# A change to a kernel

A Trainium2 kernel in Tile for eight cores. Each change is traced through the code before it is run; then its result is given, and at the end why.

## The inputs

From the reference program:

~~~python
kernel_name = 'mk_adj_ffn_d1_adj_r2_e00a68'
~~~

The reference program's inputs, by name, type and shape, before any split over the cores:

~~~text
x: bfloat16 [10000, 128]
adj: bfloat16 [10000, 10000]
L0_gnn_item_feat: bfloat16 [10000, 128]
L0_gnn_W_item: bfloat16 [128, 128]
L0_gnn_b_item: bfloat16 [128]
L0_gnn_W_user: bfloat16 [128, 128]
L0_gnn_b_user: bfloat16 [128]
L0_ffn_gate_w: bfloat16 [128, 8]
L0_ffn_gate_b: bfloat16 [8]
L0_ffn_w1: bfloat16 [8, 128, 512]
L0_ffn_b1: bfloat16 [8, 512]
L0_ffn_w2: bfloat16 [8, 512, 128]
L0_ffn_b2: bfloat16 [8, 128]
~~~

## The kernel

This version passes the check below. Lines that stand in the diff are not repeated here, as marked.

~~~python
import concourse.bass as bass
from concourse import mybir
DT = mybir.dt
ACTF = mybir.ActivationFunctionType
OP = mybir.AluOpType
AX = mybir.AxisListType
ET = mybir.EngineType
BF, F32, U32, I32 = DT.bfloat16, DT.float32, DT.uint32, DT.int32
N, D, F, E = 10000, 128, 512, 8
CAP = 1563
Q = 2496
NB = 39
REM = N - 4 * Q
NCH = 10
# ... lines 15 to 21 stand in the diff
    return (1024 * k, 128) if k < 9 else (9216, 98)
def kernel(tc, ins, outs):
    nc = tc.nc
    adj = ins["adj"]
    feat = ins["L0_gnn_item_feat"]
    x = ins["x"]
    out = outs[0]
    pid = nc.sync.snap(nc.sync.partition_id())
    base128 = nc.sync.snap(pid * 128)
    base98 = nc.sync.snap(pid * 98)
    def row_slice(k, lo=0, n=None):
        b, r = rows_of(k)
        return bass.ds((base128 if k < 9 else base98) + (b + lo), r if n is None else n)
# ... lines 35 to 61 stand in the diff
            k, p = divmod(i, NP)
            t = natp.tile([128, 4, PB * 64], BF, name="nat")
            nats[i] = t
            if k == 9:
                nc.gpsimd.memset(t[:, 3].bitcast(U32), 0)
            for a in range(4):
                cols = slice(a * Q + p * PB * 64, a * Q + (p + 1) * PB * 64)
                P = slice(32 * a, 32 * a + 32)
                if k < 9:
                    nc.sync.dma_start(
                        out=t[P], in_=adj[row_slice(k), cols].rearrange("(g s) c -> s g c", s=32)
                    )
                else:
                    nc.sync.dma_start(
# ... lines 76 to 113 stand in the diff
            es = slice(4 * h, 4 * h + 4)
            nc.sync.dma_start(out=w1[:, es], in_=ins["L0_ffn_w1"][es].rearrange("e d f -> d e f"))
            nc.sync.dma_start(
                out=w2[:, es].rearrange("p e c d -> p e (c d)"),
                in_=ins["L0_ffn_w2"][es].rearrange("e (p c) d -> p e (c d)", c=4),
            )
        onesf = cp.tile([128, 128], F32, name="onesf")
        nc.gpsimd.memset(onesf[:], 1.0)
        idf = cp.tile([128, 128], F32, name="idf")
# ... lines 123 to 143 stand in the diff
        xsT = cp.tile([128, 1024], BF, name="xsT")
        nc.gpsimd.memset(xsT[:], 0.0)
# ... lines 146 to 158 stand in the diff
            if flip[0]:
# ... lines 160 to 204 stand in the diff
            st = wp.tile([128, 6], F32, name="st")
            nc.vector.bn_stats(st[:], src)
            mv = wp.tile([128, 2], F32, name="mv", bufs=4)
            nc.vector.bn_aggr(mv[:], st[:])
            rs = wp.tile([128, 1], F32, name="rs", bufs=4)
# ... lines 210 to 321 stand in the diff
            slot = wp.tile([128, 4], F32, name="slot")
# ... lines 323 to 329 stand in the diff
            nc.vector.tensor_scalar(slot[:, 0:nt], slot[:, 0:nt], -1.0, None, op0=OP.add)
# ... lines 331 to 365 stand in the diff
                if c == 0:
                    hids[e] = wp.tile([128, 4, 512], BF, name="hid")
                p1 = f1p.tile([128, 512], F32, name="f1")
                nc.tensor.matmul(
                    p1[:].shape_from_register(wreg[e]), lhsT=w1[:, e, c::4],
                    rhs=xsE[:, e].shape_from_register(wreg[e]), start=True, stop=True,
                )
                nc.scalar.activation(
                    hids[e][:, c].shape_from_register(areg[e]), p1[:].shape_from_register(areg[e]),
                    ACTF.Relu, bias=b1[:, e, c : c + 1],
                )
            def ff2(e, c):
                if c == 0:
                    pys[e] = yp.tile([128, 512], F32, name="y")
                nc.tensor.matmul(
                    pys[e][:].shape_from_register(wreg[e]), lhsT=w2[:, e, c],
                    rhs=hids[e][:, c].shape_from_register(wreg[e]), start=(c == 0), stop=(c == 3),
                )
                if c == 3:
                    nc.scalar.activation(
                        xsE[:, e].shape_from_register(areg[e]),
                        pys[e][:].shape_from_register(areg[e]), ACTF.Identity, bias=b2T[:, e : e + 1],
                    )
                    ceng.tensor_copy(ysT[:, bass.ds(base[e], 512)], xsE[:, e])
            for e in range(E + 1):
                for c in range(4):
                    if e < E:
# ... lines 393 to 523 stand in the diff
~~~

## The check

Each version is built for the chip and then run in the instruction-level simulator with its race detector on. The run must end, and the outputs must be finite and agree with the reference within bounds. A version can fail by a data race, a semaphore race, a deadlock, NaN or inf, wrong values, a read of memory that it has not written, or a refusal by the build. The simulator fills memory that was never written with NaN and refuses most reads of bytes that still belong to an earlier tile. Tile gives a tile its slot at its first write; tiles of one tag take their slots in the order in which the code first writes them, while other ready work may be reordered; a deadlock over slots is found when the kernel is built. The race detector takes semaphore waits and drains, with what follows from them, as order. Queue order serves between TensorE's matmuls and transposes, except in the row-tile case below; on another engine it does not order a compute instruction's write after an earlier compute instruction's read, whatever the distance. It also counts as data races, when nothing orders them, two engines on one PSUM bank and 32-partition quadrant, reads included; two matmuls from different row tiles of one tiling mode into one bank and quadrant; and two Pool instructions in which different Q7 cores both read or both write the same 16 partitions, the cores being counted from each operand's start partition. A wait on an engine's compute instruction covers its earlier compute instructions. Most reads of SBUF or PSUM bytes last written under another tensor's name are refused, padding included.

## Change 1, to the kernel above

~~~diff
--- before.py
+++ after.py
@@ -15,7 +15,10 @@
 NP = 3
 PB = NB // NP
 FMAX = 3.4028234663852886e38
-BATCHES = ((0, 1, 2, 3), (4, 5, 6, 7), (8, 9))
+BATCHES = ((0, 1, 2, 3), (4, 5, 6, 7))
+DENSE = (8, 9)
+NA = 8
+W = 2 * D + 2
 def input_shard_spec():
     return {}
 def rows_of(k):
@@ -35,27 +38,24 @@
     with (
         tc.sbuf_pool(name="const", bufs=1) as cp,
         tc.sbuf_pool(name="nat", bufs=7) as natp,
-        tc.sbuf_pool(name="tt", bufs=4) as ttp,
+        tc.sbuf_pool(name="tt", bufs=3) as ttp,
         tc.sbuf_pool(name="work", bufs=2) as wp,
         tc.psum_pool(name="acc", bufs=2) as accp,
-        tc.psum_pool(name="f1", bufs=3) as f1p,
+        tc.psum_pool(name="f1", bufs=2) as f1p,
         tc.psum_pool(name="y", bufs=1) as yp,
+        tc.psum_pool(name="yd", bufs=1) as ydp,
         tc.psum_pool(name="tp", bufs=2) as tpp,
         tc.manual_schedule(engines={ET.PE, ET.DVE, ET.Activation, ET.SP}),
     ):
-        wi = cp.tile([128, 128], BF, name="wi")
-        wu = cp.tile([128, 128], BF, name="wu")
-        bi = cp.tile([1, 4, 128], BF, name="bi")
-        frem = cp.tile([REM, 128], BF, name="frem")
-        nc.scalar.dma_start(out=wi[:], in_=ins["L0_gnn_W_item"][:, :])
-        fn = cp.tile([128, NB, 2, D], BF, name="fn", tag="big")
+        fn = cp.tile([128, NB, W], BF, name="fn")
+        nc.gpsimd.memset(fn[:, :, 0:1], 1.0)
+        nc.gpsimd.memset(fn[:, :, W - 1 : W], 1.0)
         def load_f(i):
             b0, b1 = i * PB, (i + 1) * PB
             for a in range(4):
                 src = feat[a * Q : (a + 1) * Q, :].rearrange("(b q e) k -> q b (e k)", q=32, e=2)
                 (nc.scalar if a % 2 else nc.sync).dma_start(
-                    out=fn[32 * a : 32 * a + 32, b0:b1].rearrange("q b e k -> q b (e k)"),
-                    in_=src[:, b0:b1],
+                    out=fn[32 * a : 32 * a + 32, b0:b1, 1 : W - 1], in_=src[:, b0:b1]
                 )
         nats = {}
         def load_nat(i):
@@ -76,38 +76,47 @@
                         out=t[P, 0:3], in_=adj[row_slice(k, 0, 96), cols].rearrange("(g s) c -> s g c", s=32)
                     )
                     nc.sync.dma_start(out=t[32 * a : 32 * a + 2, 3], in_=adj[row_slice(k, 96, 2), cols])
-        load_f(0)
-        load_f(1)
-        load_f(2)
-        load_nat(0)
         xin = cp.tile([128, NCH, D], BF, name="xin")
         rem = cp.tile([128, NCH, REM], BF, name="rem")
         nc.gpsimd.memset(xin[:, 9], 0.0)
         nc.gpsimd.memset(rem[:, 9], 0.0)
+        wi = cp.tile([128, 128], BF, name="wi")
+        wu = cp.tile([128, 128], BF, name="wu")
+        frem = cp.tile([REM, W // 2 + 1], BF, name="frem")
+        nc.gpsimd.memset(frem[:], 0.0)
+        nc.gpsimd.memset(frem[:, 0:1], 1.0)
+        nc.gpsimd.dma_start(out=frem[:, 1 : D + 1], in_=feat[4 * Q : N, :])
+        nc.gpsimd.dma_start(out=wu[:], in_=ins["L0_gnn_W_user"][:, :])
+        nc.gpsimd.dma_start(out=wi[:], in_=ins["L0_gnn_W_item"][:, :])
+        load_nat(0)
+        load_f(0)
+        nc.sync.dma_start(
+            out=rem[:, 0:9],
+            in_=adj[0:9216, 4 * Q : N].rearrange("(k c p) d -> (c p) k d", c=8, p=128)[bass.ds(base128, 128)],
+        )
         nc.sync.dma_start(
             out=xin[:, 0:9],
             in_=x[0:9216, :].rearrange("(k c p) d -> (c p) k d", c=8, p=128)[bass.ds(base128, 128)],
         )
+        load_nat(1)
+        load_f(1)
+        load_nat(2)
+        load_f(2)
         nc.sync.dma_start(out=xin[:98, 9], in_=x[row_slice(9), :])
-        nc.sync.dma_start(
-            out=rem[:, 0:9],
-            in_=adj[0:9216, 4 * Q : N].rearrange("(k c p) d -> (c p) k d", c=8, p=128)[bass.ds(base128, 128)],
-        )
         nc.sync.dma_start(out=rem[:98, 9], in_=adj[row_slice(9), 4 * Q : N])
-        nc.gpsimd.dma_start(out=wu[:], in_=ins["L0_gnn_W_user"][:, :])
-        for i in range(4):
-            nc.gpsimd.dma_start(out=bi[:, i], in_=ins["L0_gnn_b_item"][:].unsqueeze(0))
-        nc.gpsimd.dma_start(out=frem[:], in_=feat[4 * Q : N, :])
-        bu_h = cp.tile([128, 1], BF, name="bu_h")
-        nc.gpsimd.dma_start(out=bu_h[:], in_=ins["L0_gnn_b_user"][:].unsqueeze(1))
+        bias3_h = cp.tile([3, D], BF, name="bias3_h")
+        nc.gpsimd.dma_start(out=bias3_h[0:2], in_=ins["L0_gnn_b_item"][:].partition_broadcast(2))
+        nc.gpsimd.dma_start(out=bias3_h[2:3], in_=ins["L0_gnn_b_user"][:].unsqueeze(0))
         gw_h = cp.tile([128, E], BF, name="gw_h")
         nc.gpsimd.dma_start(out=gw_h[:], in_=ins["L0_ffn_gate_w"][:, :])
-        gb_h = cp.tile([128, E], BF, name="gb_h")
-        nc.gpsimd.dma_start(out=gb_h[:], in_=ins["L0_ffn_gate_b"][:].partition_broadcast(128))
+        gb_h = cp.tile([1, E], BF, name="gb_h")
+        nc.gpsimd.dma_start(out=gb_h[:], in_=ins["L0_ffn_gate_b"][:].unsqueeze(0))
         b1_h = cp.tile([128, E, 4], BF, name="b1_h")
         nc.gpsimd.dma_start(out=b1_h[:], in_=ins["L0_ffn_b1"].rearrange("e (p c) -> p e c", c=4))
         b2_h = cp.tile([E, D], BF, name="b2_h")
         nc.gpsimd.dma_start(out=b2_h[:], in_=ins["L0_ffn_b2"][:, :])
+        b2r = cp.tile([1, E, D], BF, name="b2r")
+        nc.gpsimd.dma_start(out=b2r[:].rearrange("p e d -> p (e d)"), in_=ins["L0_ffn_b2"].rearrange("e d -> (e d)").unsqueeze(0))
         w1 = cp.tile([128, E, F], BF, name="w1")
         w2 = cp.tile([128, E, 4, D], BF, name="w2")
         def load_w(h):
@@ -123,21 +132,21 @@
         nc.gpsimd.affine_select(idf[:], onesf[:], pattern=[[1, 128]], compare_op=OP.is_equal, fill=0.0, base=0, channel_multiplier=-1)
         idb = cp.tile([128, 128], BF, name="idb")
         nc.gpsimd.tensor_copy(idb[:], idf[:])
+        mhalf = cp.tile([128, 1], F32, name="mhalf")
+        nc.gpsimd.memset(mhalf[:], -0.5)
         tri = cp.tile([128, 128], BF, name="tri")
         nc.gpsimd.affine_select(tri[:], onesf[:], pattern=[[1, 128]], compare_op=OP.is_ge, fill=0.0, base=0, channel_multiplier=-1)
         oneb = cp.tile([128, 128], BF, name="oneb")
         nc.gpsimd.memset(oneb[:], 1.0)
-        mhalf = cp.tile([128, 1], F32, name="mhalf")
-        nc.gpsimd.memset(mhalf[:], -0.5)
         ioti = cp.tile([128, 512], I32, name="ioti")
         nc.gpsimd.iota(ioti[:], pattern=[[1, 512]], base=0, channel_multiplier=0)
         iot = cp.tile([128, 512], F32, name="iot")
         nc.gpsimd.tensor_copy(iot[:], ioti[:])
-        bu = cp.tile([128, 1], F32, name="bu")
-        nc.gpsimd.tensor_copy(bu[:], bu_h[:])
+        bias3 = cp.tile([3, D], F32, name="bias3")
+        nc.gpsimd.tensor_copy(bias3[:], bias3_h[:])
         gw = cp.tile([128, E], F32, name="gw")
         nc.gpsimd.tensor_copy(gw[:], gw_h[:])
-        gb = cp.tile([128, E], F32, name="gb")
+        gb = cp.tile([1, E], F32, name="gb")
         nc.gpsimd.tensor_copy(gb[:], gb_h[:])
         b1 = cp.tile([128, E, 4], F32, name="b1")
         nc.gpsimd.tensor_copy(b1[:], b1_h[:])
@@ -146,13 +155,32 @@
         xsE = cp.tile([128, E, 512], BF, name="xsE")
         ysT = cp.tile([128, 1024], BF, name="ysT")
         nc.gpsimd.memset(ysT[:], 0.0)
+        rsT = cp.tile([3, 2, 128], F32, name="rsT")
+        nc.gpsimd.memset(rsT[:], 1.0)
+        KE = NA * E
+        eqm = cp.tile([KE, E], F32, name="eqm")
+        nc.gpsimd.memset(eqm[:], 0.0)
+        for k in range(NA):
+            nc.gpsimd.affine_select(eqm[:], eqm[:], pattern=[[-1, E]], compare_op=OP.not_equal, fill=1.0, base=-E * k, channel_multiplier=1)
+        ltm = cp.tile([KE, NA + 1], F32, name="ltm")
+        nc.gpsimd.affine_select(ltm[:], onesf[:KE, : NA + 1], pattern=[[E, NA + 1]], compare_op=OP.is_gt, fill=0.0, base=0, channel_multiplier=-1)
+        eqk = cp.tile([KE, NA + 1], F32, name="eqk")
+        nc.gpsimd.affine_select(eqk[:], onesf[:KE, : NA + 1], pattern=[[E, NA + 1]], compare_op=OP.is_gt, fill=0.0, base=E, channel_multiplier=-1)
+        nc.gpsimd.tensor_tensor(eqk[:], eqk[:], ltm[:], op=OP.subtract)
+        mlt = cp.tile([KE, NA + 1, E], F32, name="mlt")
+        meq = cp.tile([KE, NA + 1, E], F32, name="meq")
+        for dst, src in ((mlt, ltm), (meq, eqk)):
+            nc.gpsimd.tensor_tensor(
+                dst[:], src[:].unsqueeze(2).to_broadcast([KE, NA + 1, E]),
+                eqm[:].unsqueeze(1).to_broadcast([KE, NA + 1, E]), op=OP.mult,
+            )
+        mk = cp.tile([KE, 16], F32, name="mk")
+        nc.gpsimd.memset(mk[:, 0:8], 1.0)
+        nc.gpsimd.memset(mk[:, 8:16], 0.0)
+        ppid = nc.gpsimd.snap(nc.gpsimd.partition_id())
+        mpid = cp.tile([KE, 8], F32, name="mpid")
+        nc.gpsimd.tensor_copy(mpid[:], mk[:, bass.ds(8 - ppid, 8)])
         tr = nc.tensor.transpose
-        wT = cp.tile([128, 2, 128], BF, name="wT")
-        pw = tpp.tile([128, 1024], BF, name="tp")
-        tr(pw[:, 0:128], wi[:], idb[:])
-        nc.scalar.copy(wT[:, 0], pw[:, 0:128])
-        h = cp.tile([128, NB * 2, D], BF, name="h")
-        fnf = fn[:].rearrange("p b e k -> p (b e) k")
         flip = [0]
         def evac(dst, src):
             flip[0] ^= 1
@@ -160,45 +188,18 @@
                 nc.vector.tensor_copy(dst, src)
             else:
                 nc.scalar.copy(dst, src)
-        groups = [(g0, min(4, 2 * NB - g0)) for g0 in range(0, 2 * NB, 4)]
-        fts = {}
-        def h_transpose(j):
-            g0, n = groups[j]
-            pt = f1p.tile([128, 4, 128], BF, name="f1")
-            for i in range(n):
-                tr(pt[:, i], fnf[:, g0 + i], idb[:])
-            ft = wp.tile([128, 4, 128], BF, name="ft", bufs=3)
-            evac(ft[:, :n], pt[:, :n])
-            fts[j] = ft
-        def h_multiply(j):
-            g0, n = groups[j]
-            ph = tpp.tile([128, 4, 128], F32, name="tp")
-            nc.tensor.matmul(ph[:, :n], lhsT=oneb[0:1, :], rhs=bi[:, :n], start=True, stop=False)
-            for i in range(n):
-                nc.tensor.matmul(ph[:, i], lhsT=fts[j][:, i], rhs=wT[:, 0], start=False, stop=(i == n - 1))
-            evac(h[:, g0 : g0 + n], ph[:, :n])
-        h_transpose(0)
-        h_transpose(1)
-        for j in range(len(groups)):
-            if j + 2 < len(groups):
-                h_transpose(j + 2)
-            h_multiply(j)
-        hrem = cp.tile([REM, D], BF, name="hrem")
-        pr = f1p.tile([128, 1024], BF, name="f1")
-        tr(pr[:, :REM], frem[:], idb[:REM, :REM])
-        frT = wp.tile([128, REM], BF, name="frT")
-        nc.scalar.copy(frT[:], pr[:, :REM])
-        ph = tpp.tile([128, 128], F32, name="tp")
-        nc.tensor.matmul(ph[:REM, :], lhsT=oneb[0:1, :REM], rhs=bi[:, 0], start=True, stop=False)
-        nc.tensor.matmul(ph[:REM, :], lhsT=frT[:], rhs=wT[:, 0], start=False, stop=True)
-        nc.scalar.copy(hrem[:], ph[:REM, :])
-        pw = tpp.tile([128, 1024], BF, name="tp")
-        tr(pw[:, 0:128], wu[:], idb[:])
-        nc.scalar.copy(wT[:, 1], pw[:, 0:128])
+        wiT = cp.tile([128, 128], F32, name="wiT")
+        wuT = cp.tile([128, 128], BF, name="wuT")
         b2T = cp.tile([128, E], F32, name="b2T")
-        pw = tpp.tile([128, 1024], BF, name="tp")
-        tr(pw[:, 0:E], b2_h[:], idb[:E, :E])
-        nc.scalar.copy(b2T[:], pw[:, 0:E])
+        def weights_gen():
+            pw = tpp.tile([128, 1024], BF, name="tp")
+            tr(pw[:, 0:128], wi[:], idb[:])
+            tr(pw[:, 128:256], wu[:], idb[:])
+            tr(pw[:, 256 : 256 + E], b2_h[:], idb[:E, :E])
+            nc.scalar.copy(wiT[:], pw[:, 0:128])
+            nc.scalar.copy(wuT[:], pw[:, 128:256])
+            nc.scalar.copy(b2T[:], pw[:, 256 : 256 + E])
+            yield 1
         xhT = cp.tile([128, NCH, 128], BF, name="xhT")
         remT = cp.tile([REM, NCH, 128], BF, name="remT")
         def ln_stats(src):
@@ -210,112 +211,201 @@
             nc.gpsimd.tensor_scalar(rs[:], mv[:, 1:2], 1e-5, None, op0=OP.add)
             nc.gpsimd.tensor_tensor(rs[:], rs[:], mhalf[:], op=OP.pow)
             return mv, rs
-        def ln_apply(dst, src, mv, rs):
-            nc.vector.tensor_scalar(dst, src, mv[:, 0:1], rs[:], op0=OP.subtract, op1=OP.mult)
+        def rem_step(k):
+            pt = tpp.tile([128, 1024], BF, name="tp")
+            tr(pt[:REM, 128:256], rem[:, k], idb[:])
+            nc.scalar.copy(remT[:, k], pt[:REM, 128:256])
         def prep_gen(k):
             mv, rs = ln_stats(xin[:, k])
-            yield
+            yield 2
             xh = wp.tile([128, D], BF, name="xh")
-            ln_apply(xh[:], xin[:, k], mv, rs)
-            yield
+            nc.gpsimd.tensor_scalar(xh[:], xin[:, k], mv[:, 0:1], rs[:], op0=OP.subtract, op1=OP.mult)
+            yield 14
             pt = tpp.tile([128, 1024], BF, name="tp")
             tr(pt[:, 0:128], xh[:], idb[:])
-            tr(pt[:REM, 128:256], rem[:, k], idb[:])
             nc.scalar.copy(xhT[:, k], pt[:, 0:128])
-            nc.scalar.copy(remT[:, k], pt[:REM, 128:256])
+            yield 1
         x1 = cp.tile([128, NCH, D], F32, name="x1")
         z = cp.tile([128, NCH, D], F32, name="z")
-        xnb = cp.tile([128, NCH, D], BF, name="xnb")
-        oh = cp.tile([128, NCH, 2 * E], BF, name="oh")
+        xnb = cp.tile([128, NA, D], BF, name="xnb")
+        oh = cp.tile([128, 2, NCH, E], BF, name="oh")
+        ohu = cp.tile([128, len(DENSE), E], U32, name="ohu")
         prb = cp.tile([128, NCH], F32, name="prb")
         rank = cp.tile([128, NCH], F32, name="rank")
-        cnt = cp.tile([1, NCH, E], F32, name="cnt")
-        nc.gpsimd.memset(oh[:, 9], 0.0)
+        nc.gpsimd.memset(oh[:, 0, 9], 0.0)
         accs = {}
-        def transpose_piece(i):
-            tt = ttp.tile([128, 4, PB, 32], U32, name="tt")
+        def transpose_piece(i, half):
+            if half == 0:
+                tts[i] = ttp.tile([128, PB, 4, 32], U32, name="tt")
+            b = slice(0, 7) if half == 0 else slice(7, PB)
             nc.vector.transpose(
-                out=tt[:].rearrange("p g b s -> p g (b s)"), in_=nats[i][:].bitcast(U32)
-            )
-            return tt[:].bitcast(BF).rearrange("p g b (s e) -> p g b s e", e=2)
-        def main_gen(i, ttb):
+                out=tts[i][:, b], in_=nats[i][:].bitcast(U32).rearrange("p g (b w) -> p b g w", w=32)[:, b]
+            )
+        tts = {}
+        def main_gen(i):
             k, p = divmod(i, NP)
+            ttb = tts[i][:].bitcast(BF).rearrange("p b g (s e) -> p b (g s) e", e=2)
             if p == 0:
-                accs[k] = accp.tile([128, 4, 32], F32, name="acc")
-                nc.tensor.matmul(accs[k][:], lhsT=wT[:, 1], rhs=xhT[:, k], start=True, stop=False)
-                nc.tensor.matmul(accs[k][:], lhsT=hrem[:], rhs=remT[:, k], start=False, stop=False)
+                accs[k] = accp.tile([128, W // 2 + 1], F32, name="acc")
+                nc.tensor.matmul(accs[k][:], lhsT=remT[:, k], rhs=frem[:], start=True, stop=False)
             for b in range(PB):
                 for e in range(2):
-                    j = 2 * (p * PB + b) + e
+                    j = p * PB + b
                     nc.tensor.matmul(
-                        accs[k][:], lhsT=h[:, j], rhs=ttb[:, :, b, :, e], start=False, stop=(j == 2 * NB - 1)
+                        accs[k][:, e : e + D + 1], lhsT=ttb[:, b, :, e],
+                        rhs=fn[:, j, e * (D + 1) : (e + 1) * (D + 1)],
+                        start=False, stop=(j == NB - 1 and e == 1),
                     )
                 yield
         def post_gen(k):
             r = rows_of(k)[1]
-            gT = wp.tile([128, 128], F32, name="gT")
-            nc.scalar.activation(gT[:], accs[k][:].rearrange("p g s -> p (g s)"), ACTF.Relu, bias=bu[:])
-            yield
+            ag = wp.tile([128, W // 2 + 1], F32, name="ag")
+            nc.scalar.copy(ag[:], accs[k][:])
+            yield 5
+            pa = tpp.tile([128, 256], F32, name="tp")
+            tr(pa[0:2, 128:256], ag[:, 0 : D + 2 : D + 1], idf[:])
+            tr(pa[:, 0:128], ag[:, 1 : D + 1], idf[:])
+            nc.scalar.copy(rsT[0:2, k % 2], pa[0:2, 128:256])
+            agT = wp.tile([128, 128], F32, name="agT")
+            nc.scalar.copy(agT[:], pa[:, 0:128])
+            yield 6
             px = tpp.tile([128, 128], F32, name="tp")
-            tr(px[:], gT[:], idf[:])
-            nc.vector.tensor_tensor(x1[:, k], px[:], xin[:, k], op=OP.add)
+            nc.tensor.matmul(px[:], lhsT=xhT[:, k], rhs=wuT[:], start=True, stop=False)
+            nc.tensor.matmul(px[:], lhsT=rsT[:, k % 2], rhs=bias3[:], start=False, stop=False)
+            nc.tensor.matmul(px[:], lhsT=agT[:], rhs=wiT[:], start=False, stop=True)
+            yield 2
+            nc.vector.scalar_tensor_tensor(x1[:, k], px[:], 0.0, xin[:, k], op0=OP.max, op1=OP.add)
             mv, rs = ln_stats(x1[:, k])
-            yield
+            yield 5
             xn = wp.tile([128, D], F32, name="xn")
-            ln_apply(xn[:], x1[:, k], mv, rs)
-            nc.gpsimd.tensor_copy(xnb[:, k], xn[:])
-            yield
+            nc.vector.tensor_scalar(xn[:], x1[:, k], mv[:, 0:1], rs[:], op0=OP.subtract, op1=OP.mult)
+            if k < NA:
+                nc.gpsimd.tensor_copy(xnb[:, k], xn[:])
+            yield 11
             pn = tpp.tile([128, 128], F32, name="tp")
             tr(pn[:], xn[:], idf[:])
             xnT = wp.tile([128, 128], F32, name="xnT")
             nc.scalar.copy(xnT[:], pn[:])
-            yield
+            if k in DENSE:
+                xnTb = wp.tile([128, 128], BF, name="xnTb")
+                nc.scalar.copy(xnTb[:], pn[:])
+                waiting.append((dense_gen(k, xnTb), ("dense", k)))
+                next_dense()
+            yield 6
             pl = tpp.tile([128, 512], F32, name="tp")
-            nc.tensor.matmul(pl[:, 0:E], lhsT=xnT[:], rhs=gw[:], start=True, stop=True)
+            nc.tensor.matmul(pl[:, 0:E], lhsT=xnT[:], rhs=gw[:], start=True, stop=False)
+            nc.tensor.matmul(pl[:, 0:E], lhsT=onesf[0:1, :], rhs=gb[:], start=False, stop=True)
             lg = wp.tile([128, E], F32, name="lg")
-            nc.vector.tensor_tensor(lg[:], pl[:, 0:E], gb[:], op=OP.add)
+            nc.scalar.copy(lg[:], pl[:, 0:E])
+            yield 3
             mx = wp.tile([128, 8], F32, name="mx")
             nc.vector.max(mx[:], lg[:])
             ix = wp.tile([128, 8], U32, name="ix")
             nc.vector.max_index(ix[:], mx[:], lg[:])
             ixf = wp.tile([128, 1], F32, name="ixf")
             nc.vector.tensor_copy(ixf[:], ix[:, 0:1])
-            nc.vector.tensor_scalar(oh[:r, k, 0:E], iot[:r, 0:E], ixf[:r], None, op0=OP.is_equal)
-            nc.vector.tensor_scalar(oh[:r, k, E : 2 * E], iot[:r, 0:E], ixf[:r], None, op0=OP.is_gt)
+            nc.vector.tensor_scalar(oh[:r, 0, k], iot[:r, 0:E], ixf[:r], None, op0=OP.is_equal)
+            if k in DENSE:
+                nc.vector.tensor_scalar(ohu[:, k - NA], iot[:, 0:E], ixf[:], None, op0=OP.is_equal)
+            else:
+                nc.vector.tensor_scalar(oh[:r, 1, k], iot[:r, 0:E], ixf[:r], None, op0=OP.is_gt)
             ng = wp.tile([128, 1], F32, name="ng")
             nc.gpsimd.tensor_scalar(ng[:], mx[:, 0:1], -1.0, None, op0=OP.mult)
-            yield
             ex = wp.tile([128, E], F32, name="ex")
             se = wp.tile([128, 1], F32, name="se")
+            yield 8
             nc.scalar.activation(ex[:], lg[:], ACTF.Exp, bias=ng[:], accum_out=se[:])
+            yield 4
             pc = tpp.tile([128, 512], F32, name="tp")
-            nc.tensor.matmul(pc[:, 0:E], lhsT=tri[:], rhs=oh[:, k, 0:E], start=True, stop=True)
-            nc.tensor.matmul(pc[0:1, 16 : 16 + E], lhsT=oneb[:, 0:1], rhs=oh[:, k, 0:E], start=True, stop=True)
-            nc.scalar.copy(cnt[:, k], pc[0:1, 16 : 16 + E])
+            nc.tensor.matmul(pc[:, 0:E], lhsT=tri[:], rhs=oh[:, 0, k], start=True, stop=True)
+            yield 2
             junk = wp.tile([128, E], F32, name="junk")
             nc.vector.scalar_tensor_tensor(
-                junk[:], pc[:, 0:E], 1.0, oh[:, k, 0:E], op0=OP.mult, op1=OP.mult, accum_out=rank[:, k : k + 1]
+                junk[:], pc[:, 0:E], 1.0, oh[:, 0, k], op0=OP.mult, op1=OP.mult, accum_out=rank[:, k : k + 1]
             )
             nc.vector.reciprocal(prb[:, k : k + 1], se[:])
+        def nan_to_num(dst, yb):
+            fin = wp.tile([128, D], U32, name="fin")
+            nc.vector.tensor_scalar(fin[:], yb, 0.0, 0.0, op0=OP.mult, op1=OP.is_equal)
+            t1 = wp.tile([128, D], F32, name="t1")
+            nc.gpsimd.tensor_scalar(t1[:], yb, FMAX, 1e4, op0=OP.is_gt, op1=OP.mult)
+            t2 = wp.tile([128, D], F32, name="t2")
+            nc.gpsimd.tensor_scalar(t2[:], yb, -FMAX, -1e4, op0=OP.is_lt, op1=OP.mult)
+            nc.gpsimd.tensor_tensor(dst, t1[:], t2[:], op=OP.add)
+            return fin
+        def dense_gen(k, xnTb):
+            last = k == NCH - 1
+            hids, pys = {}, {}
+            ysel = wp.tile([128, D], F32, name="ysel")
+            nc.vector.memset(ysel[:], 0.0)
+            def ff1(e):
+                hids[e] = wp.tile([128, 4, 128], BF, name="hidd", bufs=4)
+                p1 = f1p.tile([128, 512], F32, name="f1")
+                for c in range(4):
+                    nc.tensor.matmul(p1[:, 128 * c : 128 * c + 128], lhsT=w1[:, e, c::4], rhs=xnTb[:], start=True, stop=True)
+                for c in range(4):
+                    src = p1[:, 128 * c : 128 * c + 128]
+                    if c % 2 if last else c == 3:
+                        nc.vector.tensor_scalar(hids[e][:, c], src, b1[:, e, c : c + 1], 0.0, op0=OP.add, op1=OP.max)
+                    else:
+                        nc.scalar.activation(hids[e][:, c], src, ACTF.Relu, bias=b1[:, e, c : c + 1])
+            def ff2(e):
+                if e % 4 == 0:
+                    pys[e // 4] = ydp.tile([128, 512], F32, name="yd")
+                    nc.tensor.matmul(
+                        pys[e // 4][:], lhsT=oneb[0:1, :], rhs=b2r[:, e : e + 4].rearrange("p e d -> p (e d)"),
+                        start=True, stop=False,
+                    )
+                py = pys[e // 4][:, D * (e % 4) : D * (e % 4) + D]
+                for c in range(4):
+                    nc.tensor.matmul(py, lhsT=hids[e][:, c], rhs=w2[:, e, c], start=False, stop=(e % 4 == 3 and c == 3))
+            def select(h):
+                for e in range(4 * h, 4 * h + 4):
+                    nc.vector.copy_predicated(
+                        ysel[:], ohu[:, k - NA, e : e + 1].to_broadcast([128, D]), pys[h][:, D * (e % 4) : D * (e % 4) + D]
+                    )
+            ff1(0)
+            yield 3
+            ff1(1)
+            for e in range(2, E):
+                yield 2
+                ff1(e)
+                yield 2
+                ff2(e - 2)
+                if e == 5:
+                    yield 2
+                    select(0)
+            yield 3
+            ff2(6)
+            yield 3
+            ff2(7)
+            select(1)
+            yb = wp.tile([128, D], F32, name="yb")
+            nc.vector.tensor_scalar(yb[:], ysel[:], prb[:, k : k + 1], None, op0=OP.mult)
+            fin = nan_to_num(z[:, k], yb[:])
+            yield 3
+            nc.vector.copy_predicated(z[:, k], fin[:], yb[:])
         def batch_gen(bi_):
             ks = BATCHES[bi_]
             nt = len(ks)
-            ceng = nc.vector if bi_ == len(BATCHES) - 1 else nc.gpsimd
+            ceng = nc.gpsimd
             T = 128 * nt
             run = wp.tile([128, 4, E], BF, name="run")
-            tot = wp.tile([128, 2 * E], BF, name="tot")
-            nc.gpsimd.tensor_tensor(tot[:], oh[:, ks[0]], oh[:, ks[1]], op=OP.add)
+            tot = wp.tile([128, 2, E], BF, name="tot")
+            nc.gpsimd.tensor_tensor(tot[:], oh[:, :, ks[0]], oh[:, :, ks[1]], op=OP.add)
             for k in ks[2:]:
-                nc.gpsimd.tensor_tensor(tot[:], tot[:], oh[:, k], op=OP.add)
-            nc.gpsimd.tensor_copy(run[:, 0], tot[:, E : 2 * E])
+                nc.gpsimd.tensor_tensor(tot[:], tot[:], oh[:, :, k], op=OP.add)
+            nc.gpsimd.tensor_copy(run[:, 0], tot[:, 1])
             for i in range(1, nt):
-                nc.gpsimd.tensor_tensor(run[:, i], run[:, i - 1], oh[:, ks[i - 1], 0:E], op=OP.add)
+                nc.gpsimd.tensor_tensor(run[:, i], run[:, i - 1], oh[:, 0, ks[i - 1]], op=OP.add)
+            yield 12
             ps = tpp.tile([128, 512], F32, name="tp")
-            nc.tensor.matmul(ps[:, 0 : 2 * E], lhsT=oneb[:], rhs=tot[:], start=True, stop=True)
+            nc.tensor.matmul(ps[:, 0 : 2 * E], lhsT=oneb[:], rhs=tot[:].rearrange("p h e -> p (h e)"), start=True, stop=True)
             nc.tensor.matmul(
                 ps[:, 64 : 64 + nt * E], lhsT=oneb[:], rhs=run[:, 0:nt].rearrange("p i e -> p (i e)"),
                 start=True, stop=True,
             )
+            yield 2
             reg_i = wp.tile([1, 2 * E], I32, name="reg_i")
             nc.vector.tensor_scalar(reg_i[:, 0:E], ps[0:1, 0:E], 1.0, None, op0=OP.max)
             nc.vector.tensor_copy(reg_i[:, E : 2 * E], ps[0:1, E : 2 * E])
@@ -323,7 +413,7 @@
             for i, k in enumerate(ks):
                 junk = wp.tile([128, E], F32, name="junk")
                 nc.vector.scalar_tensor_tensor(
-                    junk[:], ps[:, 64 + i * E : 64 + (i + 1) * E], 1.0, oh[:, k, 0:E],
+                    junk[:], ps[:, 64 + i * E : 64 + (i + 1) * E], 1.0, oh[:, 0, k],
                     op0=OP.mult, op1=OP.mult, accum_out=slot[:, i : i + 1],
                 )
             nc.vector.tensor_tensor(slot[:, 0:nt], slot[:, 0:nt], rank[:, ks[0] : ks[0] + nt], op=OP.add)
@@ -331,35 +421,37 @@
             perm = wp.tile([128, 4, 512], BF, name="perm", bufs=1)
             for i in range(nt):
                 nc.gpsimd.tensor_scalar(perm[:, i, 0:T], iot[:, 0:T], slot[:, i : i + 1], None, op0=OP.is_equal)
-            yield
-            yield
-            _, vals = nc.values_load_multi_w_load_instructions(
-                reg_i[:, :], engines=[ET.PE, ET.Activation, ceng.engine], min_val=0, max_val=512,
-                skip_runtime_bounds_check_because="counts and prefix counts of at most 512 tokens",
+            yield 30
+            why = "counts and prefix counts of at most 512 tokens"
+            _, wid = nc.values_load_multi_w_load_instructions(
+                reg_i[:, 0:E], engines=[ET.PE, ET.Activation], min_val=1, max_val=512, skip_runtime_bounds_check_because=why
+            )
+            _, base = nc.values_load_multi_w_load_instructions(
+                reg_i[:, E : 2 * E], engines=[ceng.engine], min_val=0, max_val=512, skip_runtime_bounds_check_because=why
             )
             wreg, areg = [], []
             for e in range(E):
                 pr_ = nc.tensor.shape_register(8 * bi_ + e)
-                nc.tensor.move_shape([pr_], [[(1, vals[e])]])
+                nc.tensor.move_shape([pr_], [[(1, wid[e])]])
                 ar_ = nc.scalar.shape_register(8 * bi_ + e)
-                nc.scalar.move_shape([ar_], [[(1, vals[e])]])
+                nc.scalar.move_shape([ar_], [[(1, wid[e])]])
                 wreg.append(pr_)
                 areg.append(ar_)
-            base = vals[E : 2 * E]
+            yield 4
             pd = f1p.tile([128, 512], F32, name="f1")
             for i, k in enumerate(ks):
                 nc.tensor.matmul(pd[:, 0:T], lhsT=xnb[:, k], rhs=perm[:, i, 0:T], start=(i == 0), stop=(i == nt - 1))
             nc.scalar.copy(xsT[:, 0:T], pd[:, 0:T])
             for e in range(E):
                 ceng.tensor_copy(xsE[:, e], xsT[:, bass.ds(base[e], 512)])
-            yield
+            yield 3
             permT = wp.tile([128, 4, 4, 128], BF, name="permT", bufs=1)
             for j in range(nt):
                 pt = tpp.tile([128, 1024], BF, name="tp")
                 for i in range(nt):
                     tr(pt[:, 128 * i : 128 * i + 128], perm[:, i, 128 * j : 128 * j + 128], idb[:])
-                evac(permT[:, j, 0:nt].rearrange("p i t -> p (i t)"), pt[:, 0:T])
-                yield
+                nc.scalar.copy(permT[:, j, 0:nt].rearrange("p i t -> p (i t)"), pt[:, 0:T])
+                yield 4
             hids = {}
             pys = {}
             def ff1(e, c):
@@ -393,131 +485,158 @@
                         ff1(e, c)
                     if e > 0:
                         ff2(e - 1, c)
-                    yield
+                    yield 2
+            yield 14
             ys = wp.tile([128, 4, D], BF, name="ys", bufs=1)
             pt = tpp.tile([128, 1024], BF, name="tp")
             for j in range(nt):
                 tr(pt[:, 128 * j : 128 * j + 128], ysT[:, 128 * j : 128 * j + 128], idb[:])
-            evac(ys[:, 0:nt].rearrange("p j d -> p (j d)"), pt[:, 0:T])
-            yield
+            nc.scalar.copy(ys[:, 0:nt].rearrange("p j d -> p (j d)"), pt[:, 0:T])
+            yield 6
             for i, k in enumerate(ks):
                 po = tpp.tile([128, 512], F32, name="tp")
                 for j in range(nt):
                     nc.tensor.matmul(po[:, 0:D], lhsT=permT[:, j, i], rhs=ys[:, j], start=(j == 0), stop=(j == nt - 1))
                 yb = wp.tile([128, D], F32, name="yb")
                 nc.scalar.activation(yb[:], po[:, 0:D], ACTF.Copy, scale=prb[:, k : k + 1])
-                fin = wp.tile([128, D], U32, name="fin")
-                nc.vector.tensor_scalar(fin[:], yb[:], 0.0, 0.0, op0=OP.mult, op1=OP.is_equal)
-                t1 = wp.tile([128, D], F32, name="t1")
-                nc.gpsimd.tensor_scalar(t1[:], yb[:], FMAX, 1e4, op0=OP.is_gt, op1=OP.mult)
-                t2 = wp.tile([128, D], F32, name="t2")
-                nc.gpsimd.tensor_scalar(t2[:], yb[:], -FMAX, -1e4, op0=OP.is_lt, op1=OP.mult)
-                nc.gpsimd.tensor_tensor(z[:, k], t1[:], t2[:], op=OP.add)
-                yield
+                yield 2
+                fin = nan_to_num(z[:, k], yb[:])
+                yield 8
                 nc.vector.copy_predicated(z[:, k], fin[:], yb[:])
-                yield
+                yield 1
+        pos = cp.tile([128, NCH], F32, name="pos")
+        mine = cp.tile([128, NCH, D], BF, name="mine")
+        basA = cp.tile([128, NA + 1, E], F32, name="basA")
+        def positions(k0, n, ready):
+            q = n * E
+            ncol = n + 1 if k0 == 0 else n
+            pq = tpp.tile([128, 512], F32, name="tp")
+            nc.tensor.matmul(pq[:q, 0:1], lhsT=oh[:, 0, k0 : k0 + n].rearrange("p k e -> p (k e)"), rhs=oneb[:, 0:1], start=True, stop=True)
+            cnt = wp.tile([KE, 1], F32, name="cnt")
+            nc.scalar.copy(cnt[:q], pq[:q, 0:1])
+            allc = cp.tile([q, 8, 1], F32, name=f"allc{k0}")
+            with tc.collective(replica_groups=[list(range(8))], shared_outs=[allc[:]], sems=1) as cc:
+                (recv,) = cc.sems
+                cc.remote_dma_broadcast_einops(allc[:], cnt[:q], remote_sem=recv, repeat="R p f -> S p R f")
+                cc.wait_inc(recv, 16, acquire=[allc[:]])
+            yield ready
+            tl = wp.tile([KE, 2], F32, name="tl")
+            junk = wp.tile([KE, 8], F32, name="junk8")
+            al = allc[:].rearrange("p c f -> p (c f)")
+            nc.vector.tensor_reduce(tl[:q, 0:1], al, axis=AX.X, op=OP.add)
+            nc.vector.scalar_tensor_tensor(junk[:q], al, 1.0, mpid[:q], op0=OP.mult, op1=OP.mult, accum_out=tl[:q, 1:2])
+            R = wp.tile([KE, NA + 1, E], F32, name="R")
+            nc.vector.tensor_scalar(R[:q, :ncol], mlt[:q, :ncol], tl[:q, 0:1], None, op0=OP.mult)
+            nc.vector.scalar_tensor_tensor(R[:q, :ncol], meq[:q, :ncol], tl[:q, 1:2], R[:q, :ncol], op0=OP.mult, op1=OP.add)
+            yield 6
+            pb = tpp.tile([128, 512], F32, name="tp")
+            nc.tensor.matmul(
+                pb[:, 0 : ncol * E], lhsT=onesf[:q, :], rhs=R[:q, :ncol].rearrange("p k e -> p (k e)"), start=True, stop=True
+            )
+            yield 2
+            bs = basA if k0 == 0 else wp.tile([128, NCH - NA, E], F32, name="bsB", bufs=1)
+            pbv = pb[:, 0 : ncol * E].rearrange("p (k e) -> p k e", e=E)
+            if k0 == 0:
+                nc.vector.tensor_copy(bs[:], pbv)
+            else:
+                nc.vector.tensor_tensor(bs[:], pbv, basA[:, NA : NA + 1].to_broadcast([128, n, E]), op=OP.add)
+            ohs = wp.tile([128, NA, E], F32, name="ohs", bufs=1)
+            ks = slice(k0, k0 + n)
+            nc.vector.tensor_tensor(ohs[:, :n], oh[:, 0, ks], bs[:, :n], op=OP.mult)
+            nc.vector.tensor_reduce(pos[:, ks], ohs[:, :n], axis=AX.X, op=OP.add)
+            nc.vector.tensor_tensor(pos[:, ks], pos[:, ks], rank[:, ks], op=OP.add)
+            nc.vector.tensor_scalar(pos[:, ks], pos[:, ks], float(CAP), None, op0=OP.is_le)
+            yield 1
+        def finish_gen(ks):
+            for k in ks:
+                nc.vector.scalar_tensor_tensor(mine[:, k], z[:, k], pos[:, k : k + 1], x1[:, k], op0=OP.mult, op1=OP.add)
+                yield 1
+        def send(k0, n):
+            every = cp.tile([128, 8, n, D], BF, name=f"every{k0}")
+            with tc.collective(replica_groups=[list(range(8))], shared_outs=[every[:]], sems=1) as cc:
+                (recv,) = cc.sems
+                cc.remote_dma_broadcast_einops(
+                    every[:].rearrange("p c k d -> p c (k d)"), mine[:, k0 : k0 + n].rearrange("p k d -> p (k d)"),
+                    remote_sem=recv, repeat="R p f -> S p R f",
+                )
+                cc.wait_inc(recv, 16, acquire=[every[:]])
+            yield 1
+            for k in range(k0, k0 + n):
+                b, r = rows_of(k)
+                (nc.sync if k % 2 else nc.scalar).dma_start(
+                    out=out[b : b + 8 * r, :].rearrange("(c p) d -> p c d", p=r), in_=every[:r, :, k - k0]
+                )
         NI = NCH * NP
-        for k in range(2):
-            for _ in prep_gen(k):
-                pass
-        coarse, fine = [], []
-        def advance(lst):
-            for g in list(lst):
-                try:
-                    next(g)
-                except StopIteration:
-                    lst.remove(g)
-                    done(g)
-        tags = {}
-        def done(g):
-            kind, n = tags.pop(id(g))
+        active, flags, keep = [], set(), []
+        def start(g, tag, delay=1):
+            keep.append(g)
+            active.append([delay, g, tag])
+        def tick():
+            for it in list(active):
+                it[0] -= 1
+                if it[0] <= 0:
+                    try:
+                        it[0] = next(it[1]) or 1
+                    except StopIteration:
+                        active.remove(it)
+                        done(it[2])
+        waiting = []
+        def next_dense():
+            if waiting and not any(a[2][0] == "dense" for a in active):
+                start(*waiting.pop(0), 5)
+        def done(tag):
+            flags.add(tag)
+            kind, n = tag
+            next_dense()
             if kind == "post":
-                for bi_, ks in enumerate(BATCHES):
-                    if n == ks[-1] and bi_ < len(BATCHES) - 1:
-                        start(fine, batch_gen(bi_), ("batch", bi_))
-        keep = []
-        def start(lst, g, tag):
-            tags[id(g)] = tag
-            keep.append(g)
-            lst.append(g)
-        LOOK = 5
-        for i in range(1, LOOK):
+                for b_, ks in enumerate(BATCHES):
+                    if n == ks[-1]:
+                        start(batch_gen(b_), ("batch", b_))
+                if n == NA - 1:
+                    start(positions(0, NA, 60), ("pos", 0))
+                if n == NCH - 1:
+                    start(positions(NA, NCH - NA, 1), ("pos", 1))
+            if kind in ("batch", "pos", "dense"):
+                for b_, ks in enumerate(BATCHES):
+                    if {("batch", b_), ("pos", 0)} <= flags and ("fin0", b_) not in flags:
+                        flags.add(("fin0", b_))
+                        start(finish_gen(ks), ("fin", b_))
+                if {("pos", 1)} | {("dense", k) for k in DENSE} <= flags and "fin1" not in flags:
+                    flags.add("fin1")
+                    start(finish_gen(DENSE), ("fin", "dense"))
+            if kind == "fin":
+                if {("fin", b_) for b_ in range(len(BATCHES))} <= flags and "sendA" not in flags:
+                    flags.add("sendA")
+                    start(send(0, NA), ("sent", 0))
+                if n == "dense":
+                    start(send(NA, NCH - NA), ("sent", 1))
+        LOOK = 6
+        for i in range(3, LOOK):
             load_nat(i)
-        ttbs = {0: transpose_piece(0)}
+        rem_step(0)
+        start(weights_gen(), ("w", 0), 20)
+        for i in range(1):
+            transpose_piece(i, 0)
+            transpose_piece(i, 1)
         for i in range(NI):
             k, p = divmod(i, NP)
             if i + LOOK < NI:
                 load_nat(i + LOOK)
-            if i == 3:
+            if i == 2:
                 load_w(0)
-            if i == 5:
+            if i == 4:
                 load_w(1)
-            if p == 0 and k + 2 < NCH:
-                start(coarse, prep_gen(k + 2), ("prep", k + 2))
+            if p == 1:
+                start(prep_gen(k), ("prep", k))
+                if k + 1 < NCH:
+                    rem_step(k + 1)
             if i + 1 < NI:
-                ttbs[i + 1] = transpose_piece(i + 1)
-            for _ in main_gen(i, ttbs.pop(i)):
-                advance(fine)
+                transpose_piece(i + 1, 0)
+            for s, _ in enumerate(main_gen(i)):
+                if s == 5 and i + 1 < NI:
+                    transpose_piece(i + 1, 1)
+                tick()
             if p == NP - 1:
-                start(coarse, post_gen(k), ("post", k))
-            advance(coarse)
-        while coarse or fine:
-            advance(coarse)
-            advance(fine)
-        allc = cp.tile([1, 8, NCH * E], F32, name="allc")
-        with tc.collective(replica_groups=[list(range(8))], shared_outs=[allc[:]], sems=1) as cc:
-            (recv,) = cc.sems
-            cc.remote_dma_broadcast_einops(
-                allc[:], cnt[:].rearrange("p k e -> p (k e)"), remote_sem=recv, repeat="R p f -> S p R f"
-            )
-            cc.wait_inc(recv, 16, acquire=[allc[:]])
-        for _ in batch_gen(len(BATCHES) - 1):
-            pass
-        tot = cp.tile([1, NCH, E], F32, name="tot")
-        nc.vector.tensor_reduce(
-            tot[:].rearrange("p k e -> p (k e)"), allc[:].rearrange("p c f -> p f c"), axis=AX.X, op=OP.add
-        )
-        vpid = nc.vector.snap(nc.vector.partition_id())
-        mk = cp.tile([1, 16], F32, name="mk")
-        nc.vector.memset(mk[:, 0:8], 1.0)
-        nc.vector.memset(mk[:, 8:16], 0.0)
-        mpid = cp.tile([1, 8], F32, name="mpid")
-        nc.vector.tensor_copy(mpid[:], mk[:, bass.ds(8 - vpid, 8)])
-        lowm = cp.tile([1, 8, NCH * E], F32, name="lowm")
-        nc.vector.tensor_tensor(lowm[:], allc[:], mpid[:].unsqueeze(2).to_broadcast([1, 8, NCH * E]), op=OP.mult)
-        bs = cp.tile([1, NCH, E], F32, name="bs")
-        nc.vector.tensor_reduce(
-            bs[:].rearrange("p k e -> p (k e)"), lowm[:].rearrange("p c f -> p f c"), axis=AX.X, op=OP.add
-        )
-        pre = cp.tile([1, NCH, E], F32, name="pre")
-        nc.vector.memset(pre[:, 0], 0.0)
-        for k in range(1, NCH):
-            nc.vector.tensor_tensor(pre[:, k], pre[:, k - 1], tot[:, k - 1], op=OP.add)
-        nc.vector.tensor_tensor(bs[:], bs[:], pre[:], op=OP.add)
-        pbs = tpp.tile([128, 512], F32, name="tp")
-        nc.tensor.matmul(
-            pbs[:, 0 : NCH * E], lhsT=onesf[0:1, :], rhs=bs[:].rearrange("p k e -> p (k e)"), start=True, stop=True
-        )
-        ohs = cp.tile([128, NCH, E], F32, name="ohs")
-        nc.vector.tensor_tensor(
-            ohs[:], oh[:, :, 0:E], pbs[:, 0 : NCH * E].rearrange("p (k e) -> p k e", e=E), op=OP.mult
-        )
-        pos = cp.tile([128, NCH], F32, name="pos")
-        nc.vector.tensor_reduce(pos[:], ohs[:], axis=AX.X, op=OP.add)
-        nc.vector.tensor_tensor(pos[:], pos[:], rank[:], op=OP.add)
-        nc.vector.tensor_scalar(pos[:], pos[:], float(CAP), None, op0=OP.is_le)
-        mine = cp.tile([128, NCH * D], BF, name="mine")
-        for k in range(NCH):
-            nc.vector.scalar_tensor_tensor(
-                mine[:, k * D : (k + 1) * D], z[:, k], pos[:, k : k + 1], x1[:, k], op0=OP.mult, op1=OP.add
-            )
-        every = cp.tile([128, 8, NCH * D], BF, name="every", tag="big")
-        with tc.collective(replica_groups=[list(range(8))], shared_outs=[every[:]], sems=1) as cc:
-            (recv,) = cc.sems
-            cc.remote_dma_broadcast_einops(every[:], mine[:], remote_sem=recv, repeat="R p f -> S p R f")
-            cc.wait_inc(recv, 16, acquire=[every[:]])
-        for c in range(8):
-            ev = every[:, c].rearrange("p (k d) -> p k d", d=D)
-            eng = nc.sync if c % 2 else nc.scalar
-            eng.dma_start(out=out[0:9216, :].rearrange("(k c p) d -> c p k d", c=8, p=128)[c], in_=ev[:, 0:9])
-            eng.dma_start(out=out[9216 + 98 * c : 9216 + 98 * c + 98, :], in_=ev[:98, 9])
+                start(post_gen(k), ("post", k))
+        while active:
+            tick()
~~~

### Trace

1. Hunks in diff order.
- Constants: BATCHES shrinks to chunks 0-7; DENSE=(8,9), NA=8, W=258.
- Pools: tt 4→3 bufs, f1 3→2, new PSUM pool yd. `fn` becomes [128,39,258] with columns of ones; bi, h and tag "big" go.
- Loads: reordered; bias3_h, b2r, a 130-wide frem, a 1-row gb_h.
- Constants on Pool: rsT, eqm, ltm, eqk, mlt, meq, mk, mpid.
- h precompute replaced by weights_gen, rem_step, prep_gen.
- Main: tt is [128,13,4,32], written in two halves; acc [128,130] has rows on partitions.
- post_gen reworked; dense_gen new; batch_gen on Pool with separate register loads.
- positions, finish_gen, send replace the tail; a tick scheduler replaces coarse/fine.

2. PSUM banks: acc 2 + f1 2 + y 1 + yd 1 + tp 2 = 8. The acc tile takes 520 bytes, one bank. Exactly full, legal.

3. SBUF, padded to 32 bytes. Const pool: fn 20128, w1+w2 16384, every0+every8 20480, xsT+xsE+ysT 12288, x1+z 10240, xhT+remT 5120, iot+ioti 4096, xin, mine 2560 each, b2r and xnb 2048 each, the remainder about 8 KB: 105824. nat 7*6656=46592. tt 3*6656=19968. Work: hid 8192, perm+permT 8192, hidd 4096, ys 1024, others: about 34112. The sum is 206496, against 212992 (208 KiB, as the Trainium skill's SBUF page puts it). About 6.3 KiB remain.

4. Does the new product give the old sum? e=0 takes `rhs=fn[:, j, 0:129]`, ones then even items, into acc columns 0-128. e=1 takes fn columns 129-257, odd items then ones, into acc 1-129. Features meet in 1-128; the row sums land in 0 and 129. The first matmul, `rhs=frem[:], start=True`, covers all 130 columns, with frem's column 0 one and 129 zero. So every later matmul adds onto set bits.

Per the skill's PSUM page `last_mm` has no observable effect on hardware, so on the chip a stop covering only 1-129 is harmless.

5. lhsT: `ttb[:, b, :, e]` has column g*32+s, and the nat load puts row g*32+s at [s,g]. Both transpose views are [128,7,4,32] and then [128,6,4,32], the same block order on both sides. Rows match.

6. post_gen: `ag[:, 0 : D + 2 : D + 1]` is columns 0 and 129; transposed into `rsT[0:2, k % 2]`, with row 2 still 1.0 from the memset. bias3 rows are b_item, b_item, b_user. So px = x·WuT + (sum0+sum129)·b_item + b_user + agg·WiT. Each dtype pair agrees. weights_gen runs at tick 20; px of chunk 0 comes at tick 51 (39+12). Written first.

7. Could slots of "tp" (2) lock? Holders across yields are px, pc, ps and pb. post(k) steps fall at ticks 1, 6, 12 (px), 14, 19, 30, 36, 39, 47, 51 (pc), 53 after its start. Chunks are 39 ticks, so post(k)'s pc and post(k+1)'s px both open at tick 12 of a chunk and are read at tick 14. Between ticks 13 and 14 `rem_step(k + 1)` opens a third tile.

PE stops at that transpose until px or pc is read. What stands before those reads on DVE? Only `transpose_piece(i + 1, 0)`, whose tt slot was last read by main(i-2), earlier on PE. px's read needs px and xin; pc's needs oh. None needs the third tile or the remT copy behind it on ScalarE. DVE reaches both reads, so there is a stall but no cycle.

8. Other tags. tt with 3: piece i+1 reuses i-2, finished earlier. nat: tile i+6 reuses i-1, transposed before. acc(k+2) starts long after ag of k was copied. hidd 4: ff1(e) with e-2 pending makes 3 live. yd 1: `select(0)` follows ff2(3) and precedes ff2(4), which opens the next. next_dense keeps the two dense generators apart.

Batch 0 runs from about tick 210 to 415 and batch 1 from about 367. perm (1 buf) of batch 0 is last read near 280; permT of batch 1 is written after batch 0's last po. yb is held by batch 0 to about 412 and by dense 8 from about 420. At most two are live in any case.

9. PSUM collisions: dense ff1 has ScalarE and VectorE reading one p1 bank. The tracker of banks serialises two engines within a tensor, so an order exists. ff1's four start=True matmuls are complete single groups on disjoint columns; clearing bits loses nothing. In ff2 one start covers 512 columns and the rest accumulate.

10. dense reads: `ohu[:, k - NA, e : e + 1]` is written 9 ticks after next_dense; select(0) comes about 26 after at the earliest. prb is written after 23, and yb reads it later still. xnTb of 8 and 9 are two tiles in two slots. ysel is memset before the predicated copies; z gets its Pool write before `copy_predicated`. `oh[:, 1, 8]` and `oh[:, 1, 9]` are never written, but tot and run touch chunks 0-7 only and everything else reads half 0.

11. positions(0,8): q=64; ltm is 8k-q>0, meaning an earlier chunk; eqk keeps the same chunk, and its column 8 is 1-1=0. mpid[c]=mk[8-pid+c] is 1 for c<pid. So base = totals of earlier chunks + lower cores in this chunk, matching rows 1024k+128c. positions(8,2): q=16 and ncol=2 use the top corner of the masks and add `basA[:, NA : NA + 1]`, the total of all eight chunks. basA is written near tick 433; the second call reads it near 452.

12. Does a DVE wait on `allc8` (ready=1) cycle with a held tp? It runs after post 9, when no px or pc is open and batch 1's ps is long read. No cycle. All cores trace the same collective order.

13. Scheduler: ("fin", 0) and ("fin", 1) gate sendA; "dense" gates the second. Both fire from done(). Output `"(c p) d -> p c d", p=r` with `every[:r, :, k - k0]` maps row b+c*r+p; chunk 9 uses 98. All ten chunks go out.

14. Operands: Pool never touches PSUM here (xh, tot, nan_to_num read SBUF), and its operands start at partition 0, so core splits agree. Dynamic copies reach base+512 ≤ 1024. DVE's two-SBUF inputs all start at partition 0. Padding rows: xin and rem of chunk 9 are memset, nat's g=3 is memset, so they stay finite.

15. Weighing: no fault closed on the page. The riskiest access is rem_step's third tp tile beside open px and pc; it closes because the next DVE line, `transpose_piece(i + 1, 0)`, depends on nothing behind it. Residual risk lies in slot handling at build. The forecast is a pass.

Verdict before the run: it passes the check (chance of passing: 76 in 100).

### Result

The version passed the check.

## Why change 1 passed

A near version deadlocked:

~~~text
concourse.bass_interp.DeadlockException: Deadlock detected!
Tile hidd_2644 (needed by I-2650, InstActivation from kernel.py::350) is waiting for a slot of tag 'hidd' (without tag= or offset=, a tile's tag is its name) of pool 'work' (bufs=4); all of that tag's slots are held by hidd_2533, hidd_2570, hidd_2588, hidd_2616.
Tile f1_2667 (needed by I-2668, InstMatmult from kernel.py::460) is waiting for a slot of tag 'f1' (without tag= or offset=, a tile's tag is its name) of pool 'f1' (bufs=2); all of that tag's slots are held by f1_2645, f1_2657.
If the tiles on a line above must be live at the same time, raise bufs= for their tag or give some of them another tag.
[cut]
~~~

From that version to this one:

~~~diff
--- before.py
+++ after.py
@@ -290,5 +290,6 @@
                 xnTb = wp.tile([128, 128], BF, name="xnTb")
                 nc.scalar.copy(xnTb[:], pn[:])
-                start(dense_gen(k, xnTb), ("dense", k), 5)
+                waiting.append((dense_gen(k, xnTb), ("dense", k)))
+                next_dense()
             yield 6
             pl = tpp.tile([128, 512], F32, name="tp")
@@ -337,5 +338,5 @@
             hids, pys = {}, {}
             ysel = wp.tile([128, D], F32, name="ysel")
-            nc.gpsimd.memset(ysel[:], 0.0)
+            nc.vector.memset(ysel[:], 0.0)
             def ff1(e):
                 hids[e] = wp.tile([128, 4, 128], BF, name="hidd", bufs=4)
@@ -368,7 +369,7 @@
             ff1(1)
             for e in range(2, E):
-                yield 4
+                yield 2
                 ff1(e)
-                yield 3
+                yield 2
                 ff2(e - 2)
                 if e == 5:
@@ -580,7 +581,12 @@
                         active.remove(it)
                         done(it[2])
+        waiting = []
+        def next_dense():
+            if waiting and not any(a[2][0] == "dense" for a in active):
+                start(*waiting.pop(0), 5)
         def done(tag):
             flags.add(tag)
             kind, n = tag
+            next_dense()
             if kind == "post":
                 for b_, ks in enumerate(BATCHES):
~~~

The place most likely to break was the two dense generators for chunks 8 and 9 running at once. They share `hidd` (4 buffers), and with batch 1's feed-forward they share `f1` (2).

In this version `next_dense` starts a generator only if `not any(a[2][0] == "dense" for a in active)`. One generator alone holds at most three `hidd` tiles, since `ff1(e)` precedes `ff2(e - 2)`.

The near version called `start(dense_gen(k, xnTb), ("dense", k), 5)` at once, with yields of 4 and 3. Counted from dense 8's start, dense 9 is 39 ticks later. At tick 49, `ff1(7)` of chunk 8 finds its tiles 5 and 6 and chunk 9's 0 and 1 live: four, the number the message lists. `ff2(5)`, which frees one, comes at tick 52.

The stuck activation is `hidd_2644`'s, so `f1_2645`, likely its source, is not evacuated. `f1_2657` is likely queued behind it on ScalarE. The matmul needing `f1_2667` then holds TensorE, likely ahead of `ff2(5)`.

The deciding rule comes from code and message: a slot returns only after its tile's last reader, here placed behind the waiter. The shortened yields alone end dense 8 at tick 43, before dense 9's first `ff1` at 44; no run of that variant is shown here.

The trace in hindsight. Step 8 decided it: "ff1(e) with e-2 pending makes 3 live" and "next_dense keeps the two dense generators apart" name the tag, the count and the line that the near version lacked. It did not follow how a stalled `hidd` also keeps the `f1` tiles held, so that batch 1's matmul stops TensorE. Step 15 ranked `rem_step`'s third `tp` tile as the riskiest access, while the near run broke on `hidd` and `f1`; Step 7's argument for `tp` recounts correctly. The space total in Step 3 rests on a lumped "about 34112", which its sum uses for the whole work pool; the build accepted it. The pass settles the doubt over slots at build. It settles nothing about the chip.

To carry over. When a tick scheduler can run two generators that share slot tags, count the live tiles per tag at their overlap, and check that each tile's last reader is not issued behind an instruction waiting for that slot.
